# A change to a kernel

A Trainium2 kernel in raw Bass. Each change is traced through the code before it is run; then its result is given, and at the end why.

## The inputs

The reference program's inputs, by name, type and shape:

~~~text
x: float32 [8, 512, 256]
ctx_1024: float32 [8, 64, 256]
condB_tau: float32 [8]
fside_BxS2_0: float32 [8, 64]
condB_pt: float32 [8]
_lenS2: int32 [8]
L0_xcond_Wq: float32 [256, 256]
L0_xcond_bq: float32 [256]
L0_xcond_Wk: float32 [256, 256]
L0_xcond_bk: float32 [256]
L0_xcond_Wv: float32 [256, 256]
L0_xcond_bv: float32 [256]
L0_xcond_Wo: float32 [256, 256]
L0_xcond_bo: float32 [256]
L0_ffn_gate_w: float32 [256, 8]
L0_ffn_w1: float32 [8, 256, 512]
L0_ffn_b1: float32 [8, 512]
L0_ffn_ln1_g: float32 [8, 512]
L0_ffn_ln1_b: float32 [8, 512]
L0_ffn_w2: float32 [8, 512, 256]
L0_ffn_b2: float32 [8, 256]
L0_ffn_ln_g: float32 [256]
L0_ffn_ln_b: float32 [256]
L1_xcond_Wq: float32 [256, 256]
L1_xcond_bq: float32 [256]
L1_xcond_Wk: float32 [256, 256]
L1_xcond_bk: float32 [256]
L1_xcond_Wv: float32 [256, 256]
L1_xcond_bv: float32 [256]
L1_xcond_Wo: float32 [256, 256]
L1_xcond_bo: float32 [256]
L1_ffn_W1: float32 [256, 1024]
L1_ffn_b1: float32 [1024]
L1_ffn_quantum_phases: float32 [1024]
L1_ffn_quantum_weights_real: float32 [1024]
L1_ffn_quantum_weights_imag: float32 [1024]
L1_ffn_W2: float32 [1024, 256]
L1_ffn_b2: float32 [256]
L2_xcond_W_a: float32 [256, 256]
L2_xcond_W_c: float32 [256, 512]
L2_ffn_router_w: float32 [8, 256]
L2_ffn_w1: float32 [8, 1024, 256]
L2_ffn_b1: float32 [8, 1024]
L2_ffn_w2: float32 [8, 256, 1024]
L2_ffn_b2: float32 [8, 256]
L3_xcond_Wq: float32 [256, 256]
L3_xcond_bq: float32 [256]
L3_xcond_Wk: float32 [256, 256]
L3_xcond_bk: float32 [256]
L3_xcond_Wv: float32 [256, 256]
L3_xcond_bv: float32 [256]
L3_xcond_Wo: float32 [256, 256]
L3_xcond_bo: float32 [256]
L3_ffn_w_gate: float32 [1024, 256]
L3_ffn_w_up: float32 [1024, 256]
L3_ffn_w_down: float32 [256, 1024]
~~~

## The kernel

This version passes the check below. Parts that the changes do not touch are left out, as marked.

~~~python
from contextlib import ExitStack
import numpy as np
import concourse.bass as bass
from concourse import mybir
F32 = mybir.dt.float32
BF16 = mybir.dt.bfloat16
I32 = mybir.dt.int32
U32 = mybir.dt.uint32
ALU = mybir.AluOpType
ACT = mybir.ActivationFunctionType
AX = mybir.AxisListType
P = 128
NB, SEQ, D = 8, 512, 256
TPB = SEQ // P
NT = NB * TPB
DC = D // P
S = 64
# ... lines 18 to 57 left out
def wait_pos(eng, sem, value):
    if not (isinstance(value, int) and value <= 0):
        eng.wait_ge(sem, value)
# ... lines 61 to 75 left out
class Core:
    def __init__(self, nc, ctx, a):
        self.nc, self.a = nc, a
        self.stale = []
        sem = lambda n: ctx.enter_context(nc.semaphore(n))
# ... lines 81 to 87 left out
        sb = lambda n, s, d=F32: ctx.enter_context(nc.sbuf_tensor(n, s, d))
# ... lines 89 to 91 left out
        self.mean = sb("mean", [P, NT])
        self.rstd = sb("rstd", [P, NT])
# ... lines 94 to 109 left out
        self.ident = self.cst[:, C_ID:C_ID + P]
    def xt(self, n):
        return self.x[:, bass.ds(n * D, D)]
# ... lines 113 to 117 left out
    sb = lambda n, s, d=F32: ctx.enter_context(nc.sbuf_tensor(n, s, d))
# ... lines 119 to 127 left out
    def sem(name):
        handle = ctx.enter_context(nc.semaphore(name))
        k.stale.append(handle)
        return handle
# ... lines 132 to 145 left out
    ctx, sb, ps, sem = scoped(k)
# ... lines 147 to 171 left out
class Norm:
    def __init__(self, k, sem, name, shift=None):
# ... lines 174 to 177 left out
    def statistics(self, dve, n, at=None):
        at = self.k.xt(n) if at is None else at
        dve.bn_stats(self.k.stats[:, bass.ds(n, 1), :], at).then_inc(self.taken, 1)
    def moments(self, dve, b):
        k, ch = self.k, self.chain
        tiles = bass.ds(b * TPB, TPB)
        me, ve, mo, vo = (k.stats[:, tiles, j] for j in (1, 2, 4, 5))
        d, m2, v = (k.lnt[:, j, tiles] for j in range(3))
        mean = k.mean[:, tiles]
# ... lines 187 to 189 left out
        dve.tensor_tensor(mean, me, mo, ALU.add).then_inc(ch, 1)
        dve.wait_ge(ch, 5 * b + 3)
        dve.scalar_tensor_tensor(v, d, 0.25, d, ALU.mult, ALU.mult).then_inc(ch, 1)
        dve.tensor_scalar(mean, mean, 0.5 if self.shift is None else -0.5, None, ALU.mult)
# ... lines 194 to 196 left out
    def root(self, pool, b):
        k, tiles = self.k, bass.ds(b * TPB, TPB)
        pool.wait_ge(self.var, b + 1)
        pool.tensor_tensor(k.rstd[:, tiles], k.lnt[:, 2, tiles], k.half[:, tiles], ALU.pow).then_inc(self.done, 1)
        if self.shift is not None:
            pool.wait_ge(self.done, b + 1)
            pool.tensor_tensor(self.shift[:, tiles], k.mean[:, tiles], k.rstd[:, tiles], ALU.mult).then_inc(self.centred, 1)
class Arrival:
# ... lines 205 to 218 left out
    def add(self, dve, b):
        k = self.k
        for n in range(b * TPB, (b + 1) * TPB):
            self.landed(dve, n)
            for j, added in enumerate((self.part, self.whole)):
                dve.scalar_tensor_tensor(k.xt(n), self.got[j][n % (2 * TPB)][:, :], k.wt[j][:, n:n + 1], k.xt(n),
# ... lines 225 to 230 left out
    def add_first(self, pool, n):
        k = self.k
        pool.wait_ge(self.scaled, n - 2 * TPB + 1)
        pool.tensor_tensor(k.xt(n), k.xt(n), self.got[0][n % (2 * TPB)][:, :], ALU.add).then_inc(self.part, 1)
    def add_second(self, dve, n):
# ... lines 236 to 238 left out
        dve.scalar_tensor_tensor(k.xt(n), self.got[1][n % (2 * TPB)][:, :], k.wt[1][:, n:n + 1], k.xt(n),
# ... lines 240 to 253 left out
def attention(nc, k, L):
    ctx, sb, ps, sem = scoped(k)
    a = k.a
    nm = f"a{L}_"
    W = DC * GW
    SLOTS = HPC // 2
    with ctx:
# ... lines 261 to 301 left out
        with nc.Block() as block:
# ... lines 303 to 349 left out
            def _(pe):
                def turn(b, c):
                    if c == 0:
                        pe.wait_ge(z_done, b + 1)
                        pe.wait_ge(k_done, b + 1)
                        pe.wait_ge(v_done, b + 1)
                    else:
                        pe.wait_ge(drained, DRAINS * b + 1)
                    for i in range(TPB):
                        mm = pe.transpose(pr_b[:, i * P:(i + 1) * P], z[:, i, c * P:(c + 1) * P], k.ident)
                    mm.then_inc(filled, 1)
# ... lines 361 to 414 left out
                def step(b, s):
                    for t in range(TPB):
# ... lines 417 to 423 left out
                        if t == 1 and b + 1 < NB:
                            turn(b + 1, 1)
# ... lines 426 to 429 left out
                        for g in range(GROUPS):
                            pe.wait_ge(s_sub, 2 * n + g + 1)
                            wait_pos(pe, t_evac, 2 * n + g - 1)
                            for i in range(SLOTS):
                                at = (g * SLOTS + i) * P
                                mm = pe.transpose(tr_b[g][:, i, :], pr[t % 2][:, at:at + P], k.ident)
# ... lines 436 to 440 left out
                        if t == 0 and b + 1 < NB:
                            turn(b + 1, 0)
# ... lines 443 to 452 left out
                for c in range(DC):
                    turn(0, c)
# ... lines 455 to 465 left out
            def _(act):
                def normalise(b):
                    act.wait_ge(centred, b + 1)
                    wait_pos(act, filled, FILLS * (b - 1) + ZT + 1)
                    for t in range(TPB):
                        n = b * TPB + t
                        o = act.activation(z[:, t, :], k.xt(n), ACT.Identity, bias=shift[:, n:n + 1],
                                           scale=k.rstd[:, n:n + 1])
                    o.then_inc(z_done, 1)
# ... lines 475 to 479 left out
                def drain_queries(b, s, c):
                    act.wait_ge(filled, FILLS * b + Q + c)
                    act.activation(qT[s][:, c, :], pr_b[:, :], ACT.Identity, bias=bqt[:, c, b:b + 1],
# ... lines 483 to 488 left out
                def step(b, s):
                    more = b + 1 < NB
                    for t in range(TPB):
# ... lines 492 to 513 left out
                        if t == 3 and b + 2 < NB:
                            normalise(b + 2)
# ... lines 516 to 518 left out
                normalise(0)
                for c in range(DC):
                    drain_turn(0, c)
                normalise(1)
# ... lines 523 to 532 left out
            def _(dve):
                def centre():
                    dve.scalar_tensor_tensor(shift[:, :], k.mean[:, :], -1.0, k.rstd[:, :],
# ... lines 536 to 559 left out
                def softmax(n, t):
                    wide = [bank[:, :].rearrange("p (h l) -> p h l", h=HPC) for bank in sc_b]
                    for g in range(GROUPS):
                        dve.wait_ge(s_ps, 2 * n + g + 1)
                        dve.tensor_reduce(mx[g][:, :], wide[g], AX.X, ALU.max).then_inc(s_max, 1)
# ... lines 565 to 573 left out
                def residual(n):
                    dve.wait_ge(y_ps, n + 1)
                    dve.tensor_tensor(k.xt(n), out_b[:, 0:D], k.xt(n), ALU.add).then_inc(x_added, 1)
                    dve.wait_ge(x_added, n + 1)
                    out_norm.statistics(dve, n)
# ... lines 579 to 594 left out
                def step(b, s):
                    more = b + 1 < NB
                    for t in range(TPB):
# ... lines 598 to 612 left out
                        if t == 3 or b > 0:
                            residual(n - 3)
# ... lines 615 to 649 left out
                for t in range(1, TPB):
                    residual(NT - TPB + t)
                out_norm.moments(dve, NB - 1)
def dispatch(nc, k, L):
    ctx, sb, ps, sem = scoped(k)
    nm = f"r{L}_"
    with ctx:
# ... lines 657 to 670 left out
        chosen, before = ([t3(f"{n}{s}") for s in range(2)] for n in ("chosen", "before"))
# ... lines 672 to 677 left out
        tile2 = sb(nm + "tiles", [1, NTILES])
# ... lines 679 to 690 left out
        with nc.Block() as block:
# ... lines 692 to 696 left out
            def _(pe):
                def turn(b, s):
                    pe.wait_ge(z_done, b + 1)
                    wait_pos(pe, zT_copied, b - 1)
                    for c in range(DC):
                        for t in range(TPB):
                            at = z[s][:, t * D + c * P:t * D + (c + 1) * P]
                            mm = pe.transpose(bank[s][:, c, t * P:(t + 1) * P], at, k.ident)
                    mm.then_inc(zT_ps, 1)
# ... lines 706 to 713 left out
                def step(b, s, after):
# ... lines 715 to 719 left out
                    if after(2):
                        turn(b + 2, s)
                        logits(b + 2, s)
                pe.wait_ge(w_in, 16)
                for b in range(2):
                    turn(b, b)
# ... lines 726 to 744 left out
            def _(dve):
                def normalise(b, s):
                    wait_pos(dve, z_kept, b - 1)
                    wait_pos(dve, zT_ps, b - 1)
                    for t in range(TPB):
                        n = b * TPB + t
                        o = dve.tensor_scalar(z[s][:, t * D:(t + 1) * D], k.xt(n), k.mean[:, bass.ds(n, 1)],
                                              k.rstd[:, bass.ds(n, 1)], ALU.subtract, ALU.mult)
                    o.then_inc(z_done, 1)
# ... lines 754 to 757 left out
                def route(b, s, first):
                    n = b * ROUTE_STEPS
                    tiles = bass.ds(b * TPB, TPB)
# ... lines 761 to 765 left out
                    for j in range(TOPK):
                        largest = top[j][:, tiles]
                        n = then(n, dve.tensor_reduce(largest, src[:, :, :], AX.X, ALU.max))
                        n = then(n, dve.tensor_tensor(eq[:, :, :], src[:, :, :], bc(largest[:, :, None]), ALU.is_equal))
                        n = then(n, dve.tensor_tensor(cand[:, :, :], eq[:, :, :], code_e, ALU.mult))
                        n = then(n, dve.tensor_reduce(code[:, :], cand[:, :, :], AX.X, ALU.max))
                        n = then(n, dve.tensor_tensor(hot[j][:, tiles, :], cand[:, :, :], bc(code[:, :, None]), ALU.is_equal))
                        if j == 0:
                            n = then(n, dve.scalar_tensor_tensor(rest[:, :, :], hot[0][:, tiles, :], -3e38, src[:, :, :],
                                                                 ALU.mult, ALU.add))
                            src = rest
                    n = then(n, dve.tensor_tensor(chosen[s][:, :, :], hot[0][:, tiles, :], hot[1][:, tiles, :], ALU.add))
# ... lines 778 to 790 left out
                    for j in range(TOPK):
                        n = then(n, dve.tensor_tensor(prod[:, :, :], place[:, :, :], hot[j][:, tiles, :], ALU.mult))
                        n = then(n, dve.tensor_reduce(pf[j][:, tiles], prod[:, :, :], AX.X, ALU.add))
                        o = dve.tensor_copy(sent_to[j][:, tiles], pf[j][:, tiles])
# ... lines 795 to 800 left out
                normalise(0, 0)
                normalise(1, 1)
                def ahead_step(b, s, after):
                    route(b, s, is_first(b))
                    if after(2):
                        normalise(b + 2, s)
# ... lines 807 to 837 left out
                n = then(n, dve.tensor_reduce(tile2[:, :], ended[:, :, :], AX.X, ALU.add))
# ... lines 839 to 845 left out
                n = then(n, dve.tensor_reduce(tile2[:, :], ended[:, :, :], AX.X, ALU.add))
# ... lines 847 to 850 left out
                for j in range(TOPK):
                    n = then(n, dve.tensor_tensor(moved[:, :, :], hot[j][:, :, :],
                                                  shift[:, None, :].to_broadcast([P, NT, E]), ALU.mult))
                    n = then(n, dve.tensor_reduce(gap[:, :], moved[:, :, :], AX.X, ALU.add))
# ... lines 855 to 897 left out
def experts(nc, k, L):
    ctx, sb, ps, sem = scoped(k)
    a = k.a
    nm = f"e{L}_"
    F = F0 if L == 0 else F2
    FC = F // P
    norm = L == 0
    A = 2 if norm else 1
    with ctx:
# ... lines 907 to 926 left out
        y_b = ps(nm + "py", [P, 512])
# ... lines 928 to 936 left out
        with nc.Block() as block:
# ... lines 938 to 955 left out
            def _(pe):
                def turn(j, s):
                    pe.wait_ge(x_in[s], 8 * j + (8 if s else 16))
                    wait_pos(pe, xT_copied, j)
                    for c in range(DC):
                        mm = pe.transpose(xT_b[:, c * P:(c + 1) * P], xin[s][:, c * P:(c + 1) * P], k.ident)
                    mm.then_inc(xT_ps, 1)
# ... lines 963 to 972 left out
                def step(j, s, first, more):
                    pe.wait_ge(h_ready, j + 1)
                    wait_pos(pe, gelu_done, j)
                    for f in range(FC):
                        mm = pe.transpose(hT_b[:, f, :], h[s][:, f * P:(f + 1) * P], k.ident)
# ... lines 978 to 980 left out
                    if more(A + 1):
                        turn(j + A + 1, (s + A + 1) % 2)
# ... lines 983 to 990 left out
                for j in range(A):
                    turn(j, j)
                    layer1(j, j)
                turn(A, A % 2)
                over_tiles(pe, step, A + 1)
            @block.scalar
            def _(act):
                def copy(j, s):
                    act.wait_ge(xT_ps, j + 1)
                    act.activation(xT[s][:, :, :], xT_b[:, 0:D].rearrange("p (c q) -> p c q", c=DC),
                                   ACT.Copy).then_inc(xT_copied, 1)
# ... lines 1002 to 1004 left out
                def step(j, s, first, more):
                    e = act.value_load(k.owner[0:1, bass.ds(j, 1)], min_val=0, max_val=E - 1)
                    act.wait_ge(hT_ps, j + 1)
                    for f in range(FC):
                        col = bass.ds(e * FC + f, 1)
                        g = act.activation(hT[s][:, f, :], hT_b[:, f, :], ACT.Gelu, bias=bt[:, col],
                                           scale=gt[:, col] if norm else 1.0)
                    g.then_inc(gelu_done, 1)
                    if more(A + 1):
                        copy(j + A + 1, (s + A + 1) % 2)
# ... lines 1015 to 1017 left out
                for j in range(A + 1):
                    copy(j, j % 2)
# ... lines 1020 to 1074 left out
def experts_gelu(nc, k):
    ctx, sb, ps, sem = scoped(k)
    a = k.a
    nm = "e2_"
    F, FC = F2, F2 // P
    N1 = DC * F
    with ctx:
# ... lines 1082 to 1097 left out
        with nc.Block() as block:
# ... lines 1099 to 1112 left out
            def _(pe):
                def turn(j, s):
                    pe.wait_ge(x_in[s], 8 * j + (8 if s else 16))
                    wait_pos(pe, xT_copied, j)
                    for c in range(DC):
                        mm = pe.transpose(xT_b[:, c * P:(c + 1) * P], xin[s][:, c * P:(c + 1) * P], k.ident)
                    mm.then_inc(xT_ps, 1)
# ... lines 1120 to 1136 left out
                def step(j, s, first, more):
                    if more(1):
                        layer1(j + 1, 1 - s)
                    if more(2):
                        turn(j + 2, s)
                    layer2(j, s)
                pe.wait_ge(k.w_in, k.w_count)
                turn(0, 0)
                layer1(0, 0)
                turn(1, 1)
                over_tiles(pe, step, 2)
            @block.scalar
            def _(act):
                def copy(j, s):
                    act.wait_ge(xT_ps, j + 1)
                    act.activation(xT[s][:, :, :], xT_b[:, 0:D].rearrange("p (c q) -> p c q", c=DC),
                                   ACT.Copy).then_inc(xT_copied, 1)
                def gelu(j, s):
                    e = owner(act, j)
                    act.wait_ge(h_ps, j + 1)
                    for f in range(FC):
                        g = act.activation(hT[s][:, f, :], h_b[s][:, f, :], ACT.Gelu,
                                           bias=bt[:, bass.ds(e * FC + f, 1)])
# ... lines 1160 to 1163 left out
                def step(j, s, first, more):
                    if more(1):
                        gelu(j + 1, 1 - s)
                    if more(2):
                        copy(j + 2, s)
# ... lines 1169 to 1171 left out
                copy(0, 0)
                gelu(0, 0)
                copy(1, 1)
# ... lines 1175 to 1196 left out
def combine(nc, k):
    ctx, sb, ps, sem = scoped(k)
    nm = "c2_"
    with ctx:
        got = [[sb(f"{nm}g{j}_{r}", [P, D]) for r in range(RING)] for j in range(TOPK)]
        before = 32 * (NT // RING) * k.gathers
        k.gathers += 1
        part, whole = sem(nm + "part"), sem(nm + "whole")
        with nc.Block() as block:
# ... lines 1206 to 1215 left out
            def _(dve):
                with dve.Fori(0, NT // RING) as i:
                    for r in range(RING):
                        n = i * RING + r
                        at = k.xt(n)
# ... lines 1221 to 1228 left out
def combine_norm(nc, k):
    ctx, sb, ps, sem = scoped(k)
    nm = "c0_"
    with ctx:
        g = sb(nm + "g", [P, D])
        got = [[sb(f"{nm}g{j}_{r}", [P, D]) for r in range(RING)] for j in range(TOPK)]
        before = 32 * (NT // RING) * k.gathers
# ... lines 1236 to 1239 left out
        with nc.Block() as block:
# ... lines 1241 to 1278 left out
            def _(dve):
                def add(b):
                    tiles = [(b * TPB + t, k.z[:, bass.ds((b * TPB + t) * D, D)]) for t in range(TPB)]
                    for t, (n, at) in enumerate(tiles):
# ... lines 1283 to 1285 left out
                    for n, at in tiles:
# ... lines 1287 to 1289 left out
                def normalise(b):
                    dve.wait_ge(z_norm.done, b + 1)
                    for t in range(TPB):
                        n = b * TPB + t
                        at = k.z[:, bass.ds(n * D, D)]
                        v = dve.tensor_scalar(at, at, k.mean[:, bass.ds(n, 1)], k.rstd[:, bass.ds(n, 1)],
                                              ALU.subtract, ALU.mult)
                    v.then_inc(u_done, 1)
                    dve.wait_ge(u_done, b + 1)
                    dve.tensor_tensor(span(k.z, b), span(k.z, b), g[:, None, :].to_broadcast([P, TPB, D]),
                                      ALU.mult).then_inc(m_done, 1)
                    dve.wait_ge(m_done, b + 1)
                    dve.tensor_tensor(span(k.x, b), span(k.x, b), span(k.z, b), ALU.add).then_inc(x_done, 1)
                    dve.wait_ge(x_done, b + 1)
                    for t in range(TPB):
                        x_norm.statistics(dve, b * TPB + t)
                    x_norm.moments(dve, b)
                dve.wait_ge(w_in, 16)
                add(0)
                with dve.Fori(0, NB - 1) as b:
                    add(b + 1)
                    normalise(b)
                normalise(NB - 1)
def mixture(nc, k, L):
    ctx, sb, ps, sem = scoped(k)
# ... lines 1315 to 1339 left out
def load_ternary(eng, k):
    for t, c in zip(k.f3_raw, ("gate", "up", "down")):
        eng.dma_start(t[:, :], k.a[f"L3_ffn_w_{c}"]).then_inc(k.f3_in, 16)
def quantum_ffn(nc, k):
    ctx, sb, ps, sem = scoped(k)
    nm = "f1_"
    a = k.a
    HS = 4
    FC = F1 // P
    with ctx:
        w1, w2, par, b2 = k.f1
        turn_t, half_t, cs, c_ = (sb(nm + n, [P, 2, FC]) for n in ("turn", "near", "cs", "c"))
# ... lines 1352 to 1358 left out
        yb = [ps(f"{nm}y{s}", [P, 512]) for s in range(2)]
# ... lines 1360 to 1364 left out
        with nc.Block() as block:
            @block.gpsimd
            def _(pool):
                pool.wait_ge(w_in, 64)
                def bias(b):
# ... lines 1370 to 1372 left out
                bias(0)
                with pool.Fori(1, NB) as b:
                    bias(b)
# ... lines 1376 to 1378 left out
            def _(dve):
# ... lines 1380 to 1413 left out
                def normalise(b, s, t):
                    m = b * TPB + t
                    if t == 0:
                        wait_pos(dve, zT_ps, b - 1)
                    o = dve.tensor_scalar(z[s][:, t, :], k.xt(m), k.mean[:, bass.ds(m, 1)],
                                          k.rstd[:, bass.ds(m, 1)], ALU.subtract, ALU.mult)
                    if t == TPB - 1:
                        o.then_inc(z_done, 1)
# ... lines 1422 to 1443 left out
                def residual(b, t):
                    m = b * TPB + t
                    dve.wait_ge(y_ps, m + 1)
                    dve.tensor_tensor(k.xt(m), yb[t % 2][:, 0:D], k.xt(m), ALU.add).then_inc(x_added, 1)
# ... lines 1448 to 1451 left out
                def step(b, s, after):
                    dve.wait_ge(b_done, b + 1)
                    def between(f):
                        if f < TPB and after(2):
                            normalise(b + 2, s, f)
                        if f % 2 == 1:
                            residual(b, f // 2)
                        elif f > 0:
                            statistics(b, f // 2 - 1)
                    if after(1):
# ... lines 1462 to 1467 left out
                for b in range(2):
                    for t in range(TPB):
                        normalise(b, b, t)
# ... lines 1471 to 1473 left out
            def _(act):
# ... lines 1475 to 1477 left out
                def copy(b, s):
                    act.wait_ge(zT_ps, b + 1)
                    act.activation(zT[s][:, :, :], bank[:, :, :], ACT.Copy).then_inc(zT_copied, 1)
                def turns(m, f):
                    act.wait_ge(h_ps, m + 1)
                    act.activation(u[f % HS][:, :], hb[f % HS][:, :], ACT.Identity, bias=c_[:, 1, f:f + 1],
# ... lines 1484 to 1494 left out
                copy(0, 0)
                copy(1, 1)
                k.ahead(act)
                hidden(0)
                def step(b, s, after):
                    if after(1):
                        hidden(b + 1, lambda f: copy(b + 2, s) if f == 6 and after(2) else None)
                over_batches_ahead(act, step)
            @block.tensor
            def _(pe):
                pe.wait_ge(w_in, 64)
                def turn(b, s):
                    pe.wait_ge(z_done, b + 1)
                    wait_pos(pe, zT_copied, b)
                    for c in range(DC):
                        for t in range(TPB):
                            mm = pe.transpose(bank[:, c, t * P:(t + 1) * P], z[s][:, t, c * P:(c + 1) * P], k.ident)
                    mm.then_inc(zT_ps, 1)
# ... lines 1513 to 1519 left out
                def second(b, s, f):
# ... lines 1521 to 1526 left out
                    for g in range(half * FC // 2, (half + 1) * FC // 2):
                        mm = pe.matmul(yb[t % 2][:, 0:D], q[s][:, g, t * P:(t + 1) * P], w2[:, g, :],
# ... lines 1529 to 1531 left out
                turn(0, 0)
                turn(1, 1)
# ... lines 1534 to 1536 left out
                def step(b, s, after):
                    if after(1):
                        pe.wait_ge(zT_copied, b + 2)
                    for f in range(FC):
                        if after(1):
                            hidden(b + 1, 1 - s, f)
                        second(b, s, f)
                        if f == 5 and after(2):
                            turn(b + 2, s)
                over_batches_ahead(pe, step)
F1_CHAIN = 18
def window_attention(nc, k):
    ctx, sb, ps, sem = scoped(k)
    nm = "a2_"
    a = k.a
    with ctx:
# ... lines 1553 to 1567 left out
        yb = [ps(f"{nm}yb{s}", [P, 512]) for s in range(2)]
# ... lines 1569 to 1576 left out
        with nc.Block() as block:
# ... lines 1578 to 1586 left out
            def _(dve):
# ... lines 1588 to 1605 left out
                def normalise(b, s):
                    wait_pos(dve, zT_ps, b - 1)
                    for t in range(TPB):
                        m = b * TPB + t
                        o = dve.tensor_scalar(z[s][:, t, :], k.xt(m), k.mean[:, bass.ds(m, 1)],
                                              k.rstd[:, bass.ds(m, 1)], ALU.subtract, ALU.mult)
                    o.then_inc(z_done, 1)
# ... lines 1613 to 1617 left out
                def softmax(b, s, between):
# ... lines 1619 to 1627 left out
                    dve.tensor_reduce(mx[:, :], p, AX.X, ALU.max).then_inc(s_max, 1)
# ... lines 1629 to 1632 left out
                    dve.tensor_reduce(sm[:, :], p, AX.X, ALU.add).then_inc(s_sum, 1)
# ... lines 1634 to 1637 left out
                def residual(b, s):
                    dve.wait_ge(t_done, (b + 1) * TPB)
                    xs = k.x[:, bass.ds(b * (TPB * D), TPB * D)].rearrange("p (t d) -> p t d", t=TPB)
                    dve.tensor_tensor(xs, th[s][:, :, :], xs, ALU.add).then_inc(x_added, 1)
# ... lines 1642 to 1646 left out
                def step(b, s, after):
                    softmax(b, s, lambda: None if is_first(b) else residual(b - 1, 1 - s))
                    if after(1):
                        prepare(b + 1, 1 - s)
                    if after(2):
                        normalise(b + 2, s)
                    if not is_first(b):
                        statistics(b - 1)
                normalise(0, 0)
                normalise(1, 1)
                prepare(0, 0)
                over_batches_ahead(dve, step)
                residual(NB - 1, 1)
# ... lines 1660 to 1665 left out
            def _(act):
                act.wait_ge(v, 9)
                act.activation(gauss[:, :], dist[:, :], ACT.Exp, scale=-1.0 / DEV_POW).then_inc(ga, 1)
                def copy(b, s):
                    act.wait_ge(zT_ps, b + 1)
                    wait_pos(act, y_ps, (b - 1) * TPB)
                    act.activation(zT[s][:, :, :], bank[:, :, :], ACT.Copy).then_inc(zT_copied, 1)
                def step(b, s, after):
                    act.wait_ge(s_sub, b + 1)
                    act.activation(pr[s][:, :, :], pr[s][:, :, :], ACT.Exp).then_inc(e_done, 1)
                    if after(1):
                        copy(b + 1, 1 - s)
                    act.wait_ge(t_ps, b + 1)
                    act.activation(pT[:, :], tb[:, 0:TPB // 2 * P], ACT.Copy).then_inc(t_copied, 1)
                    wait_pos(act, x_added, b - 1)
                    for t in range(TPB):
                        m = b * TPB + t
                        act.wait_ge(y_ps, m + 1)
                        act.activation(th[s][:, t, :], yb[t % 2][:, 0:D], ACT.Tanh).then_inc(t_done, 1)
                copy(0, 0)
                k.ahead(act)
                over_batches_ahead(act, step)
            @block.tensor
            def _(pe):
                pe.wait_ge(w_in, 64)
                def turn(b, s):
                    pe.wait_ge(z_done, b + 1)
                    wait_pos(pe, zT_copied, b)
                    for c in range(DC):
                        for t in range(TPB):
                            mm = pe.transpose(bank[:, c, t * P:(t + 1) * P], z[s][:, t, c * P:(c + 1) * P], k.ident)
                    mm.then_inc(zT_ps, 1)
                def prepare(b, s):
                    pe.wait_ge(cx_in[s], 16 * b + (16 if s else 32))
                    wait_pos(pe, c_read, b)
                    for c in range(DC):
                        for kk in range(DC):
                            pe.matmul(cb[:, c * S:(c + 1) * S], wa[:, kk, c * P:(c + 1) * P], cx[s][:, kk, 0, :],
                                      start=(kk == 0), stop=(kk == DC - 1))
                    for kk in range(DC):
                        mm = pe.matmul(cb[:, D:2 * D], cx[s][:, kk, :, :].rearrange("p j l -> p (j l)"), wc[:, kk, :],
                                       start=(kk == 0), stop=(kk == DC - 1))
                    mm.then_inc(c_ps, 1)
                def scores(b, s):
                    pe.wait_ge(zT_copied, b + 1)
                    pe.wait_ge(c_read, b + 1)
                    wait_pos(pe, s_read, b)
                    for t in range(TPB):
                        for kk in range(DC):
                            mm = pe.matmul(sbk[:, t * S:(t + 1) * S], zT[s][:, kk, t * P:(t + 1) * P], ac[s][:, kk, :],
                                           start=(kk == 0), stop=(kk == DC - 1))
                    mm.then_inc(s_ps, 1)
                def step(b, s, after):
                    if after(1):
                        turn(b + 1, 1 - s)
                        prepare(b + 1, 1 - s)
                    pe.wait_ge(p_done, b + 1)
                    for g in range(TPB // 2):
                        mm = pe.transpose(tb[:, g * P:(g + 1) * P],
                                          pr[s][:, 2 * g:2 * g + 2, :].rearrange("p t l -> p (t l)"), k.ident)
                    mm.then_inc(t_ps, 1)
                    if after(1):
                        scores(b + 1, 1 - s)
                    pe.wait_ge(t_copied, b + 1)
                    for t in range(TPB):
                        m = b * TPB + t
                        wait_pos(pe, t_done, m - 1)
                        for kk in range(DC):
                            pe.matmul(yb[t % 2][:, 0:D], zT[s][:, kk, t * P:(t + 1) * P], wc[:, DC + kk, :],
                                      start=(kk == 0), stop=False)
                        half = slice(t % 2 * S, (t % 2 + 1) * S)
                        pe.matmul(yb[t % 2][:, 0:D], pT[half, t // 2 * P:(t // 2 + 1) * P], cc[s][half, :],
                                  start=False, stop=True).then_inc(y_ps, 1)
                turn(0, 0)
                prepare(0, 0)
                scores(0, 0)
                over_batches_ahead(pe, step)
def ternary_ffn(nc, k, out):
    ctx, sb, ps, sem = scoped(k)
    nm = "f3_"
# ... lines 1746 to 1752 stand in the diff
        su = [sb(f"{nm}su{s}", [P, TPB]) for s in range(2)]
        g_ = [sb(f"{nm}g{s}", [P, F3]) for s in range(2)]
        h = [sb(f"{nm}h{s}", [P, F3]) for s in range(2)]
        hm, hd, hs, hw = ([sb(f"{nm}{n}{s}", [P, 1]) for s in range(2)] for n in ("hm", "hd", "hs", "hw"))
        hT = [sb(f"{nm}hT{s}", [P, FC, P], BF16) for s in range(2)]
        up, down = sb(nm + "up", [P, 1]), sb(nm + "down", [P, 1])
        wq = {c: sb(nm + "wq" + c, [P, 2 * F3], BF16) for c in "gud"}
        wsum, wmean, wscale = (sb(nm + n, [P, 3]) for n in ("wsum", "wmean", "wscale"))
        xb = ps(nm + "xb", [P, SEQ])
        gb, ub = ps(nm + "gb", [P, F3]), ps(nm + "ub", [P, F3])
        hb = ps(nm + "hb", [P, FC, P])
        yb = ps(nm + "yb", [P, 512])
        w_in, v, tot_ps, magic_set = k.f3_in, sem(nm + "v"), sem(nm + "tot"), sem(nm + "magic")
        w_clip, w_done = sem(nm + "w_clip"), sem(nm + "w_done")
        z_done, z_max, z_clip, z_scale, z_gain, z_round, x_ps, x_copied = (
            sem(nm + n) for n in ("z", "z_max", "z_clip", "z_scale", "z_gain", "z_round", "x_ps", "x_copied"))
        g_ps, u_ps, g_done, h_done, h_max, h_clip, h_scale, h_round, h_tp, h_copied, y_ps, x_added = (
            sem(nm + n) for n in ("g_ps", "u_ps", "g_done", "h", "h_max", "h_clip", "h_scale", "h_round",
                                  "h_tp", "h_copied", "y_ps", "x"))
        stored = sem(nm + "stored")
        wg = wq["g"][:, :].rearrange("p (c f) -> p c f", c=DC)
        wu = wq["u"][:, :].rearrange("p (c f) -> p c f", c=DC)
        wd = wq["d"][:, :].rearrange("p (c f) -> p c f", c=FC)
        raw = k.f3_raw
        with nc.Block() as block:
            @block.gpsimd
            def _(pool):
                pool.memset(up[:, :], MAGIC).then_inc(magic_set, 1)
                pool.memset(down[:, :], -MAGIC).then_inc(magic_set, 1)
            @block.vector
            def _(dve):
                n = [0]
                def then(op):
# ... lines 1786 to 1800 stand in the diff
                    dve.reciprocal(sc[:, :], zd[:, :]).then_inc(z_scale, 1)
                def gains(s):
                    dve.tensor_scalar(sg[s][:, :], zd[:, :], wmean[:, 0:1], None, ALU.mult).then_inc(z_gain, 1)
                    dve.tensor_scalar(su[s][:, :], zd[:, :], wmean[:, 1:2], None, ALU.mult)
                def product(m, t, s):
                    dve.wait_ge(g_done, m + 1)
                    dve.wait_ge(u_ps, m + 1)
                    dve.scalar_tensor_tensor(h[t % 2][:, :], ub[:, :], su[s][:, t:t + 1], g_[t % 2][:, :],
                                             ALU.mult, ALU.mult).then_inc(h_done, 1)
                def hidden_scale(m, t):
                    u = t % 2
                    dve.wait_ge(h_done, m + 1)
                    dve.tensor_reduce(hm[u][:, :], h[u][:, :], AX.X, ALU.max, apply_absolute_value=True).then_inc(h_max, 1)
                    dve.wait_ge(h_max, m + 1)
                    dve.tensor_scalar(hd[u][:, :], hm[u][:, :], 1e-5, 1.0 / 127.0, ALU.max, ALU.mult).then_inc(h_clip, 1)
                    dve.wait_ge(h_clip, m + 1)
                    dve.reciprocal(hs[u][:, :], hd[u][:, :]).then_inc(h_scale, 1)
                    dve.tensor_scalar(hw[u][:, :], hd[u][:, :], wmean[:, 2:3], None, ALU.mult)
                def residual(m, t):
                    dve.wait_ge(y_ps, m + 1)
                    dve.scalar_tensor_tensor(k.xt(m), yb[:, 0:D], hw[t % 2][:, :], k.xt(m),
                                             ALU.mult, ALU.add).then_inc(x_added, 1)
                def step(b, s, after):
                    for t in range(TPB):
                        m = b * TPB + t
                        if t < TPB - 1:
# ... lines 1827 to 1848 stand in the diff
                gains(0)
# ... lines 1850 to 1866 stand in the diff
                    act.activation(xT[s][:, c, :], xb[:, :], ACT.Identity, bias=down[:, :]).then_inc(x_copied, 1)
                def silu(m, t, s):
                    act.wait_ge(g_ps, m + 1)
                    act.activation(g_[t % 2][:, :], gb[:, :], ACT.Silu, scale=sg[s][:, t:t + 1]).then_inc(g_done, 1)
                def round_h(m, t):
                    act.wait_ge(h_scale, m + 1)
                    act.activation(h[t % 2][:, :], h[t % 2][:, :], ACT.Identity, bias=up[:, :],
                                   scale=hs[t % 2][:, :]).then_inc(h_round, 1)
                def copy_h(m, t):
                    act.wait_ge(h_tp, m + 1)
                    act.activation(hT[t % 2][:, :, :], hb[:, :, :], ACT.Identity, bias=down[:, :]).then_inc(h_copied, 1)
                def step(b, s, after):
# ... lines 1879 to 1897 stand in the diff
                    act.wait_ge(w_clip, j + 1)
                    act.activation(wq[c][:, :], raw[j][:, :], ACT.Identity, bias=down[:, :]).then_inc(w_done, 1)
                    if j == 1:
# ... lines 1901 to 1914 stand in the diff
                        for c in range(DC):
                            mm = pe.matmul(dst[:, j * 512:(j + 1) * 512], xT[s][:, c, t * P:(t + 1) * P],
                                           w[:, c, j * 512:(j + 1) * 512], start=(c == 0), stop=(c == DC - 1))
                    return mm
                def gate(m, t, s):
                    wait_pos(pe, g_done, m)
                    layer(gb, wg, t, s).then_inc(g_ps, 1)
                def lift(m, t, s):
                    wait_pos(pe, h_done, m)
                    layer(ub, wu, t, s).then_inc(u_ps, 1)
                def turn_h(m, t):
                    pe.wait_ge(h_round, m + 1)
                    wait_pos(pe, h_copied, m)
                    for f in range(FC):
                        mm = pe.transpose(hb[:, f, :], h[t % 2][:, f * P:(f + 1) * P], k.ident)
                    mm.then_inc(h_tp, 1)
                def second(m, t):
                    pe.wait_ge(h_copied, m + 1)
                    wait_pos(pe, x_added, m)
                    for f in range(FC):
                        mm = pe.matmul(yb[:, 0:D], hT[t % 2][:, f, :], wd[:, f, :], start=(f == 0), stop=(f == FC - 1))
                    mm.then_inc(y_ps, 1)
                def step(b, s, after):
                    for t in range(TPB):
                        m = b * TPB + t
                        ahead = (m + 2, t + 2, s) if t < TPB - 2 else (m + 2, t + 2 - TPB, 1 - s)
                        more = t < TPB - 2 or after(1)
                        if t == TPB - 2 and after(1):
                            pe.wait_ge(x_copied, DC * b + 2 * DC)
# ... lines 1944 to 1960 stand in the diff
                pe.wait_ge(w_done, 2)
                lift(0, 0, 0)
                gate(1, 1, 0)
                pe.wait_ge(w_done, 3)
                lift(1, 1, 0)
                over_batches_ahead(pe, step)
            @block.sync
            def _(sp):
                def step(b, s, first, last):
                    sp.wait_ge(x_added, b * TPB + TPB)
                    xs = k.x[:, bass.ds(b * (TPB * D), TPB * D)].rearrange("p (t d) -> p t d", t=TPB)
                    sp.dma_start(out[bass.ds(b, 1)].rearrange("b (t p) d -> p (b t) d", p=P), xs).then_inc(stored, 16)
                over_batches(sp, step)
                sp.wait_ge(stored, 16 * NB)
def load_early(nc, k, load):
    with nc.Block() as block:
        @block.sync
        def _(sp):
            load(sp, k)
def store_stage(nc, k, out):
    ctx, sb, ps, sem = scoped(k)
    with ctx:
        stored = sem("stored")
        with nc.Block() as block:
            @block.sync
            def _(sp):
                for b in range(NB):
                    sp.dma_start(out[b].rearrange("(t p) d -> p t d", p=P),
                                 k.x[:, b * TPB * D:(b + 1) * TPB * D].rearrange("p (t d) -> p t d", t=TPB)
                                 ).then_inc(stored, 16)
                sp.wait_ge(stored, 16 * NB)
def build(nc, a, out, stages="a0 m0 a1 f1 w2 m2 a3 f3"):
    nothing = lambda sp: None
    with ExitStack() as ctx:
        k = Core(nc, ctx, a)
        todo = stages.split()
        layers = [int(st[1]) for st in todo if st[0] == "a"]
        k.first_att = layers[0]
        load_stage(nc, k)
        weights = ExitStack()
        room = lambda n, words: weights.enter_context(nc.sbuf_tensor(n, [P, words], F32))
        def run(st, ahead=nothing):
            k.ahead = ahead
            if not k.loading:
                clean_stage(nc, k)
            if st[0] == "a":
                attention(nc, k, int(st[1]))
            elif st[0] == "m":
                after = [L for L in layers if L > int(st[1])]
                k.next_att = after[0] if after and layers[0] <= int(st[1]) else None
                mixture(nc, k, int(st[1]))
            elif st == "f1":
                quantum_ffn(nc, k)
            elif st == "w2":
                window_attention(nc, k)
            elif st == "f3":
                ternary_ffn(nc, k, out)
        def m0_weights(eng):
            load_first_layers(eng, k, 0, range(E))
            load_second_layers(eng, k, 0)
        def first_stage(st):
            return todo[0] == st
        if "m0" in todo:
            k.w1, k.w2 = room("m0_w1", E * DC * F0), room("m0_w2", E * F0 // P * D)
            k.w_count = 16 * 2 * E
            k.late = m0_weights if first_stage("m0") else nothing
        if "a0" in todo:
            run("a0", m0_weights if "m0" in todo else nothing)
        if "m0" in todo:
            run("m0")
            weights.close()
        if "m2" in todo:
            before = k.w_count if "m0" in todo else 0
            k.w_count = before + 16 * 2 * E
            k.w2 = room("m2_w2", E * F2 // P * D)
# ... lines 2036 to 2074 left out
def layout(inputs):
# ... lines 2076 to 2102 left out
    for n in ("gate", "up", "down"):
# ... lines 2104 to 2117 left out
~~~

## The check

Each version is built for the chip and then run in the instruction-level simulator with its race detector on. The run must end, and the outputs must be finite and agree with the reference within bounds. A version can fail by a data race, a semaphore race, a deadlock, NaN or inf, wrong values, a read of memory that it has not written, or a refusal by the build. The simulator fills memory that was never written with NaN and refuses most reads of bytes that still belong to an earlier tile. The race detector takes semaphore waits and drains, with what follows from them, as order. Queue order serves between TensorE's matmuls and transposes, except in the row-tile case below; on another engine it does not order a compute instruction's write after an earlier compute instruction's read, whatever the distance. It also counts as data races, when nothing orders them, two engines on one PSUM bank and 32-partition quadrant, reads included; two matmuls from different row tiles of one tiling mode into one bank and quadrant; and two Pool instructions in which different Q7 cores both read or both write the same 16 partitions, the cores being counted from each operand's start partition. A wait on an engine's compute instruction covers its earlier compute instructions. Most reads of SBUF or PSUM bytes last written under another tensor's name are refused, padding included.

## Change 1, to the kernel above

~~~diff
--- before.py
+++ after.py
@@ -1746,7 +1746,7 @@
     a = k.a
     FC = F3 // P
     with ctx:
-        z = sb(nm + "z", [P, TPB, D])
+        z = [sb(f"{nm}z{s}", [P, TPB, D]) for s in range(2)]
         xT = [sb(f"{nm}xT{s}", [P, DC, SEQ], BF16) for s in range(2)]
         am, zd, sc = (sb(nm + n, [P, TPB]) for n in ("am", "zd", "sc"))
         sg = [sb(f"{nm}sg{s}", [P, TPB]) for s in range(2)]
@@ -1786,15 +1786,16 @@
                     n[0] += 1
                     op.then_inc(v, 1)
                     dve.wait_ge(v, n[0])
-                def normalise(b, tiles):
-                    wait_pos(dve, x_ps, DC * b)
+                def normalise(b, s, tiles):
+                    wait_pos(dve, x_ps, DC * b - DC)
                     for t in tiles:
                         m = b * TPB + t
-                        dve.tensor_scalar(z[:, t, :], k.xt(m), k.mean[:, bass.ds(m, 1)], k.rstd[:, bass.ds(m, 1)],
+                        dve.tensor_scalar(z[s][:, t, :], k.xt(m), k.mean[:, bass.ds(m, 1)], k.rstd[:, bass.ds(m, 1)],
                                           ALU.subtract, ALU.mult).then_inc(z_done, 1)
-                def scales(b):
+                def scales(b, s):
                     dve.wait_ge(z_done, TPB * (b + 1))
-                    dve.tensor_reduce(am[:, :], z[:, :, :], AX.X, ALU.max, apply_absolute_value=True).then_inc(z_max, 1)
+                    wait_pos(dve, z_round, TPB * b)
+                    dve.tensor_reduce(am[:, :], z[s][:, :, :], AX.X, ALU.max, apply_absolute_value=True).then_inc(z_max, 1)
                     dve.wait_ge(z_max, b + 1)
                     dve.tensor_scalar(zd[:, :], am[:, :], 1e-5, 1.0 / 127.0, ALU.max, ALU.mult).then_inc(z_clip, 1)
                     dve.wait_ge(z_clip, b + 1)
@@ -1827,22 +1828,22 @@
                             product(m + 1, t + 1, s)
                         elif after(1):
                             product(m + 1, 0, 1 - s)
+                        if t < TPB - 1 or after(1):
+                            hidden_scale(m + 1, t + 1)
                         if not (is_first(b) and t == 0):
                             residual(m - 1, t - 1)
-                        if t < TPB - 1 or after(1):
-                            hidden_scale(m + 1, t + 1)
-                        if t == 0 and after(1):
-                            scales(b + 1)
-                            gains(1 - s)
-                        if t >= 2 and after(2):
-                            normalise(b + 2, (2 * t - 4, 2 * t - 3))
+                        if t < 2 and after(2):
+                            normalise(b + 2, s, (2 * t, 2 * t + 1))
+                        if t == 2 and after(2):
+                            scales(b + 2, s)
+                            gains(s)
                 dve.wait_ge(w_in, 48)
                 for j in range(3):
                     dve.tensor_reduce(wsum[:, j:j + 1], raw[j][:, :], AX.X, ALU.add,
                                       apply_absolute_value=True).then_inc(v, 1)
                 n[0] = 3
-                normalise(0, range(TPB))
-                scales(0)
+                normalise(0, 0, range(TPB))
+                scales(0, 0)
                 dve.wait_ge(tot_ps, 1)
                 then(dve.tensor_scalar(wmean[:, :], yb[:, 0:3], 1.0 / (D * F3), 1e-5, ALU.mult, ALU.max))
                 then(dve.reciprocal(wscale[:, :], wmean[:, :]))
@@ -1850,17 +1851,19 @@
                 for j in range(3):
                     then(dve.tensor_scalar(raw[j][:, :], raw[j][:, :], wscale[:, j:j + 1], 1.0, ALU.mult, ALU.min))
                     dve.tensor_scalar(raw[j][:, :], raw[j][:, :], -1.0, MAGIC, ALU.max, ALU.add).then_inc(w_clip, 1)
-                normalise(1, range(TPB))
+                normalise(1, 1, range(TPB))
+                scales(1, 1)
+                gains(1)
                 product(0, 0, 0)
                 hidden_scale(0, 0)
                 over_batches_ahead(dve, step)
                 residual(NT - 1, TPB - 1)
             @block.scalar
             def _(act):
-                def round_z(b, tiles):
+                def round_z(b, s, tiles):
                     act.wait_ge(z_scale, b + 1)
                     for t in tiles:
-                        act.activation(z[:, t, :], z[:, t, :], ACT.Identity, bias=up[:, :],
+                        act.activation(z[s][:, t, :], z[s][:, t, :], ACT.Identity, bias=up[:, :],
                                        scale=sc[:, t:t + 1]).then_inc(z_round, 1)
                 def copy(b, s, c):
                     act.wait_ge(x_ps, DC * b + c + 1)
@@ -1879,19 +1882,22 @@
                     for t in range(TPB):
                         m = b * TPB + t
                         round_h(m, t)
-                        if t < 2 and after(1):
-                            round_z(b + 1, (2 * t, 2 * t + 1))
+                        if t == 1 and after(1):
+                            copy(b + 1, 1 - s, 0)
                         if t < TPB - 2:
                             silu(m + 2, t + 2, s)
                         elif after(1):
                             act.wait_ge(z_gain, b + 2)
                             silu(m + 2, t + 2 - TPB, 1 - s)
+                        if t == 1 and after(1):
+                            copy(b + 1, 1 - s, 1)
                         copy_h(m, t)
-                        if t == 1 and after(1):
-                            for c in range(DC):
-                                copy(b + 1, 1 - s, c)
+                        if t == 0 and after(1):
+                            round_z(b + 1, 1 - s, (2, 3))
+                        if t == TPB - 1 and after(2):
+                            round_z(b + 2, s, (0, 1))
                 act.wait_ge(magic_set, 2)
-                round_z(0, range(TPB))
+                round_z(0, 0, range(TPB))
                 for c in range(DC):
                     copy(0, 0, c)
                 for j, c in enumerate("gud"):
@@ -1901,14 +1907,15 @@
                         act.wait_ge(z_gain, 1)
                         silu(0, 0, 0)
                 silu(1, 1, 0)
+                round_z(1, 1, (0, 1))
                 over_batches_ahead(act, step)
             @block.tensor
             def _(pe):
-                def turn(b, c):
+                def turn(b, s, c):
                     pe.wait_ge(z_round, TPB * (b + 1))
                     wait_pos(pe, x_copied, DC * b + c)
                     for t in range(TPB):
-                        mm = pe.transpose(xb[:, t * P:(t + 1) * P], z[:, t, c * P:(c + 1) * P], k.ident)
+                        mm = pe.transpose(xb[:, t * P:(t + 1) * P], z[s][:, t, c * P:(c + 1) * P], k.ident)
                     mm.then_inc(x_ps, 1)
                 def layer(dst, w, t, s):
                     for j in range(F3 // 512):
@@ -1944,17 +1951,17 @@
                         if more:
                             gate(*ahead)
                         turn_h(m, t)
+                        if t == 1 and after(1):
+                            turn(b + 1, 1 - s, 1)
                         if more:
                             lift(*ahead)
-                        if t == 1 and after(1):
-                            turn(b + 1, 0)
                         second(m, t)
-                        if t == 1 and after(1):
-                            turn(b + 1, 1)
+                        if t == 0 and after(1):
+                            turn(b + 1, 1 - s, 0)
                 pe.wait_ge(v, 3)
                 pe.matmul(yb[:, 0:3], k.cst[:, C_ONE:C_ONE + P], wsum[:, :], start=True, stop=True).then_inc(tot_ps, 1)
                 for c in range(DC):
-                    turn(0, c)
+                    turn(0, 0, c)
                 pe.wait_ge(x_copied, DC)
                 pe.wait_ge(w_done, 1)
                 gate(0, 0, 0)
~~~

### Trace

1. The diff in order.
   - `z` becomes two tensors, each [P, TPB, D] fp32, 4 KiB per partition.
   - `normalise` takes `s` and waits `x_ps` at `DC * b - DC`. `scales` takes `s` and gains a `z_round` wait.
   - DVE `step`: `hidden_scale(m + 1, t + 1)` moves above `residual(m - 1, t - 1)`. `normalise(b + 2)` moves to t = 0, 1, and `scales(b + 2)` with `gains(s)` to t = 2.
   - DVE prologue: `scales(1, 1)` and `gains(1)` are added.
   - ACT: `round_z` takes `s` and is split over t = 3 and t = 0 of the following step. The two `copy` calls are moved apart, and `round_z(1, 1, (0, 1))` is added to the prologue.
   - PE: `turn` takes `s`. Turn 0 goes to the end of t = 0, turn 1 between `turn_h` and `lift` at t = 1.

2. `z` reuse. In step 0, `normalise(2, 0, (0, 1))` waits `x_ps >= 2`, which both transposes of batch 0 out of `z[0]` supply. Those waited `z_round >= 4`, so the ACT rounding of `z[0]` is covered too. Middle trip b = 3: `normalise(5, 1)` waits `x_ps >= 8`, the turns of batches 0 to 3. In the prologue `normalise(1, 1)` writes a tensor nobody has used. Every half is written under its own name before `scales` reads it: for batch 2 the eight earlier increments plus four meet `z_done >= 12`. Closed. The growth is 4 KiB per partition and the total cannot be formed from the printed lines.

3. Single `am`, `zd`, `sc`. Can `scales(b + 2)` overwrite `sc` while ACT still rounds batch b + 1? `wait_pos(dve, z_round, TPB * b)` with b = 2 gives 8: all four tiles of batches 0 and 1. ACT supplies four in `round_z(0, 0, range(TPB))`, two in the prologue and two at t = 0 of step 0, reaching 8. `zd` was last read by `gains`. After `gains(1)` come `product(0, 0, 0)` and `hidden_scale`, whose `h_done` wait covers those reads. Closed by the printed waits.

4. `sg[s]` and `su[s]` at t = 2. `gains(s)` overwrites batch b's factors. `product(m + 1)` for tile 4b + 3 waits `g_done >= 4b + 4`, so every `silu` of batch b is over. The DVE read of `su[s]` by that product is covered by `hidden_scale`'s `dve.wait_ge(h_done, m + 1)`, which now stands before `gains`. `z_gain` reaches b + 3 there, and ACT asks for b + 2 when it starts batch b + 1. No fault.

5. Progress. At b = 0, t = 0, ACT ends with `round_z(1, 1, (2, 3))`; `z_scale` is already 2 and `z_round` becomes 8. PE ends t = 0 with `turn(1, 1, 0)`, needing `z_round >= 8` and `x_copied >= 2`. At t = 1 ACT `copy(1, 1, 0)` needs `x_ps >= 3`, which is that turn, and raises `x_copied` to 3. PE then runs `turn(1, 1, 1)` on `x_copied >= 3`, and ACT's second copy follows on `x_ps >= 4`. `silu(3)` needs only `gate(3)`, issued before it. ACT at t = 3 needs `z_scale >= 3`, which DVE gives at t = 2 after `z_round >= 8`. In the last two trips `after(2)` and `after(1)` drop matching pieces on all three engines. No cycle appears.

6. `xT[1 - s]` is overwritten by the copies of batch b + 1 at t = 1 of step b. Its last readers are the layers of batch b - 1, issued on PE ahead of `turn(b + 1, ...)`. The `x_ps` wait covers them.

7. The moved `residual`. The h-side scalars have two slots by tile parity. `hidden_scale(m + 1, t + 1)` writes `hw[u]` with `u = (t + 1) % 2`. `residual(m - 1, t - 1)` reads `hw[t % 2]` of its own argument, that is slot (t - 1) % 2. Are these the same slot? With t = 1, b = 0: `hidden_scale(2, 2)` writes `hw[0]`, and `residual(0, 0)` reads `hw[0]`. With t = 2: `hw[1]` is written for tile 3 and read for tile 1. At t = 0 of b = 3: tile 13 writes `hw[1]`, and tile 11 with local t - 1 = -1 reads `hw[1]`. Always the same slot. The old order read first and wrote afterwards; the new order writes first.

8. Does anything order the write and the read? The write `dve.tensor_scalar(hw[u][:, :], hd[u][:, :], wmean[:, 2:3], None, ALU.mult)` carries no increment. The next DVE instruction is the residual, after only `dve.wait_ge(y_ps, m + 1)`. For tile 0 that asks `y_ps >= 1`, from `second(0, 0)`, which needs `h_copied >= 1`, hence `h_tp`, `h_round` and `h_scale` of tile 0. PE work ahead of `second(0, 0)` includes `lift(2)`, needing `h_done >= 2`, which is `product(1)`. `product(1)` precedes `hidden_scale(2, 2)` in the DVE queue, so it covers nothing of that write. For a later tile, `second(m - 1)` also waits `x_added >= m - 1`, from `residual(m - 2)`, again earlier than the write. No chain reaches it.

9. The Trainium skill's Vector engine page states that back-to-back DVE operations do not make a read after a write safe, and that a [P, 1] result used as the very next operation's scalar is read stale. Here `hw` is exactly such a scalar. The pair is therefore an unordered write and read of one [P, 1] buffer.

10. The value is also wrong if the write does land: tile 0's product is scaled by tile 2's `hw`. In the final trip at t = 3 no `hidden_scale` runs, so tiles 30 and 31 are right, while tiles 0 to 29 take the wrong row scale. That is finite and would surface only in the output comparison.

11. Weighing. The buffers `z`, `sc`, `sg`, `su`, `xT` and the turn order close. The `hw` pair fails on every schedule at b = 0, t = 1. The detector should meet the unordered access during the run, ahead of any comparison of outputs. The forecast is a data race on `hw`, with wrong values as the second face of the same move.

Verdict before the run: it fails with a data race (chance of passing: 3 in 100).

### Result

The version failed with a data race.

~~~text
RaceCondition: Single-core race (core 0)
READ(f3_hw0) without proper synchronization with prior op WRITE(f3_hw0) which is DVE instruction #3148, but this READ is only synchronized with DVE instructions through #3146.
Prior Instruction I-16821 : DVE TensorScalarPtr out=[dt.float32@f3_hw0_set:[[1, 128], [1, 1]]] in=[dt.float32@f3_hd0_set:[[1, 128], [1, 1]], dt.float32@f3_wmean_set+2:[[3, 128], [1, 1]]] op0=AluOpType.mult reverse0=False op1=AluOpType.bypass reverse1=False apply_transpose=False is_tensor_scalar_addr=False is_scalar_tensor_tensor=False is_tensor_tensor_scan=False negate_second_output=False 
Current Instruction I-16823 : DVE TensorScalarPtr wait:S[f3_y_ps]>=1 out=[dt.float32@x_res_set:[[8192, 128], [1, 256]]] in=[dt.float32@psum_set+3584:[[4096, 128], [1, 256]], dt.float32@f3_hw0_set:[[1, 128], [1, 1]], dt.float32@x_res_set:[[8192, 128], [1, 256]]] op0=AluOpType.mult reverse0=False op1=AluOpType.add reverse1=False apply_transpose=False is_tensor_scalar_addr=False is_scalar_tensor_tensor=True is_tensor_tensor_scan=False negate_second_output=False  update:S[f3_x]++1
~~~

## Trying a fix

Steps 7 and 8 found it: DVE #3148 is the prior write of `f3_hw0`, by `hidden_scale(2, 2)`; the read waiting `f3_y_ps` >= 1 is `residual(0, 0)`, synchronized only through #3146. With the two parity slots kept, the repair must read the old scale first, so `residual` returns above; a wait alone would still deliver tile 2's scale.

~~~diff
--- before.py
+++ after.py
@@ -1829,8 +1829,8 @@
                         elif after(1):
                             product(m + 1, 0, 1 - s)
+                        if not (is_first(b) and t == 0):
+                            residual(m - 1, t - 1)
                         if t < TPB - 1 or after(1):
                             hidden_scale(m + 1, t + 1)
-                        if not (is_first(b) and t == 0):
-                            residual(m - 1, t - 1)
                         if t < 2 and after(2):
                             normalise(b + 2, s, (2 * t, 2 * t + 1))
~~~

The `h_max` and `h_clip` waits now stand between the residual's read of `hw` and its overwrite, and two tiles of waits stand between a write and its use. `hidden_scale` still precedes `gains`, so `su` stays covered. `residual(m - 1)` waits for `second(m - 1)`, which needs only DVE work of earlier trips, so no cycle appears. A second fault hidden in the moved turns or roundings remains the risk, but their counts close. Chance of passing: 92 in 100.

The patched version passed the check.

The pass bears out the order of the pair, though the patched version was not run on a chip. The patch cures the fault and gives up only the earlier place of `hidden_scale`, whose chain again waits behind `residual`. The forecast's "two tiles of waits" is false: one `hidden_scale` call stands between a write and its use, and none for tile 31, where the `x_added` wait in `second` orders it.

## Why change 1 failed

The write of `hw` carries no increment, and DVE queue order does not secure a read after a write: the message reports the read as synchronized only through #3146, short of the write #3148, and the Trainium skill's Vector engine page gives the rule. Before the change, the waits of `hidden_scale(m)` had covered the write of tile m - 1's factor. By the code, once the early write has landed the chip scales tile 0 by tile 2's factor: real harm, not run.

The trace in hindsight. Steps 7 and 8 decided it and hold: the shared parity slot, then the missing chain from the unmarked write to the residual. Step 10's count holds by the code: residuals of tiles 0 to 29 each follow the `hidden_scale` two tiles ahead, while tiles 30 and 31 do not. That wrong-factor fault was not run, and the restored order removes it. The closures of `z`, `sc`, `sg`, `su` and the turn order fit the patched version, which leaves those lines as they are. The loop driver `over_batches_ahead`, with its `after` and `s`, is among the left-out lines, so steps 2, 5 and 10 took its trips from how the printed code uses them; the pair of steps 7 and 8 at b = 0, t = 1 is printed in full.

To carry over. When a producer for tile m + 1 is moved ahead of a consumer of tile m - 1 on one engine, recount the slots of every buffer they share: two parity slots collide. Check also that the consumer's waits reach the write, by its own increment or by that of a later compute instruction on its engine, or that a drain stands between them.
